# A change to a kernel

A Trainium2 kernel in raw Bass. Each change is traced through the code before it is run; then its result is given, and at the end why.

## The inputs

The reference program's inputs, by name, type and shape:

~~~text
L0_attn_x: float32 [8, 1024, 256]
L0_attn_W_in: float32 [256, 512]
L0_attn_b_in: float32 [512]
L0_attn_conv_w: float32 [256, 1, 4]
L0_attn_conv_b: float32 [256]
L0_attn_W_bc: float32 [256, 32]
L0_attn_b_bc: float32 [32]
L0_attn_W_dt: float32 [256, 256]
L0_attn_b_dt: float32 [256]
L0_attn_A_log: float32 [256, 16]
L0_attn_D: float32 [256]
L0_attn_W_out: float32 [256, 256]
L0_attn_b_out: float32 [256]
L0_attn_ln_g: float32 [256]
L0_attn_ln_b: float32 [256]
L0_ffn_gate_w: float32 [256, 8]
L0_ffn_w1: float32 [8, 256, 512]
L0_ffn_b1: float32 [8, 512]
L0_ffn_ln1_g: float32 [8, 512]
L0_ffn_ln1_b: float32 [8, 512]
L0_ffn_w2: float32 [8, 512, 256]
L0_ffn_b2: float32 [8, 256]
L0_ffn_ln_g: float32 [256]
L0_ffn_ln_b: float32 [256]
~~~

## The kernel

This version passes the check below. Parts that the changes do not touch are left out, as marked.

~~~python
import numpy as np
import concourse.bass as bass
from concourse import mybir
from contextlib import ExitStack, contextmanager
ALU = mybir.AluOpType
ACT = mybir.ActivationFunctionType
AX = mybir.AxisListType
F32 = mybir.dt.float32
BF16 = mybir.dt.bfloat16
I32 = mybir.dt.int32
BATCH, SEQ, DIM, STATE, TAPS = 8, 1024, 256, 16, 4
EXPERTS, HIDDEN = 8, 512
P = 128
EPS = 1e-5
KD = DIM // P
KH = HIDDEN // P
TOKENS = BATCH * SEQ
TILES = TOKENS // P
CHUNK = 512
TPC = CHUNK // P
CHUNKS = TOKENS // CHUNK
# ... lines 22 to 29 stand in the diff
BLOCKS = EXPERTS * REGION + IDLE_BLOCKS
GROUP = 8
TURNS = TILES // GROUP
PARTS = 3
BC = 2 * STATE
TASKS = ["ssm0", "ssm1", "gate0", "bc", "dt0", "dt1", "gate1", None]
CONV_TURN = TASKS.index("ssm1") + 1
# ... lines 37 to 43 stand in the diff
    def mark(self, ins):
        ins.then_inc(self.sem, 1)
        self.n += 1
    def wait(self):
        self.eng.wait_ge(self.sem, self.base + self.n)
# ... lines 49 to 55 left out
def build_program(nc, x, W_in, b_in, conv_w, conv_b, W_bc, b_bc, W_dt, b_dt, A_log, D_skip, W_out, b_out,
                  ln_g, ln_b, gate_w, w1, b1, ln1_g, ln1_b, w2, b2, fln_g, fln_b, out):
    x = x.rearrange("b t d -> (b t) d")
# ... lines 59 to 65 stand in the diff
    b2_parts_d = nc.dram_tensor("b2_parts_d", [PARTS, EXPERTS * DIM], BF16).ap()
    ctx = ExitStack()
    with ctx:
        def sb(name, shape, dt=F32):
            return ctx.enter_context(nc.sbuf_tensor(name, shape, dt))
# ... lines 71 to 75 left out
        w2_sb = sb("w2_sb", [P, EXPERTS, KH, DIM])
# ... lines 77 to 79 left out
        b2_rows = sb("b2_rows", [PARTS, EXPERTS, DIM], BF16)
# ... lines 81 to 85 left out
        b_in_sb = sb("b_in_sb", [P, 2 * KD])
        conv_w_sb = sb("conv_w_sb", [P, KD, TAPS])
        conv_b_sb = sb("conv_b_sb", [P, KD])
        b_dt_sb = sb("b_dt_sb", [P, KD])
        b_bc_sb = sb("b_bc_sb", [PARTS * BC, 1])
        A_sb = sb("A_sb", [P, KD, STATE])
        D_sb = sb("D_sb", [P, KD])
        diagD = sb("diagD", [P, KD, P])
        ident = sb("ident", [P, P])
        before = sb("before", [P, P])
        ones = sb("ones", [P, P])
        ones_bf = sb("ones_bf", [PARTS, P], BF16)
        pick = sb("pick", [PARTS * BC, STATE, P], BF16)
        eps_col = sb("eps_col", [P, 1])
        half_neg = sb("half_neg", [P, 1])
# ... lines 101 to 103 left out
        b_out_rep = sb("b_out_rep", [P, DIM])
        weight = sb("weight", [P, TILES, 2])
        place = sb("place", [P, TILES, 2], I32)
# ... lines 107 to 113 stand in the diff
            def take(self, *shape):
                n = int(np.prod(shape))
                v = self.tensor[:, self.at:self.at + n]
                self.at += n
                assert self.at <= self.size, (self.at, self.size)
                if len(shape) == 2:
                    return v.rearrange("p (a b) -> p a b", a=shape[0])
                if len(shape) == 3:
                    return v.rearrange("p (a b c) -> p a b c", a=shape[0], b=shape[1])
                return v
# ... lines 124 to 127 left out
        x_conv = scan_area.take(KD, CHUNK)
        dtx = scan_area.take(KD, CHUNK)
        gate_silu = [scan_area.take(KD, CHUNK)]
        dt_sb = [scan_area.take(KD, CHUNK)]
# ... lines 132 to 136 left out
        h_sb = scan_area.take(4, KD, CHUNK)
        scan_more = Carve(sb("more", [P, 7300]), 7300)
        B_rep = [scan_more.take(2, CHUNK) for _ in range(2)]
        xpad = scan_more.take(KD, TAPS - 1 + CHUNK)
        mid = scan_more.take(KD, CHUNK)
        gated = scan_more.take(KD, CHUNK)
        bc_f = scan_more.take(CHUNK)[0:PARTS * BC, :]
        bc_rest = scan_more.take(CHUNK)[0:PARTS * BC, :]
# ... lines 145 to 150 stand in the diff
        e_g0, e_g1, e_b0, e_b1 = (more_again.take(DIM) for _ in range(4))
        estats = [more_again.take(2, 2, 6) for _ in range(END_BUFS)]
# ... lines 153 to 162 left out
        expert_f, block_f = early.take(LOADED), early.take(LOADED)
# ... lines 164 to 172 left out
        result_row, region_shift, place_step = (results.take(TILES, 2) for _ in range(3))
        h_last = sb("h_last", [P, KD, STATE])
# ... lines 175 to 187 stand in the diff
        psY = pb("psY", [P, KD * CHUNK])
        psC = pb("psC", [P, 2 * CHUNK])
        psB = pb("psB", [P, CHUNK])
        psH = pb("psH", [P, HIDDEN])
        psT = pb("psT", [P, HIDDEN])
        psX = pb("psX", [P, HIDDEN])
        psTr = [psH, psT]
        names = """gate_zero w_small w_mamba w_ffn w_end biases_in pads_found pad_fill b_split b_split_out b_rows_in consts_pool zeros_ready
# ... lines 196 to 204 stand in the diff
        S = {n: sem(n) for n in names}
        block = ctx.enter_context(nc.Block())
# ... lines 207 to 216 left out
        for dst, src, n in ((b_in_sb, b_in, 2 * KD), (conv_b_sb, conv_b, KD), (b_dt_sb, b_dt, KD), (D_sb, D_skip, KD)):
# ... lines 218 to 233 left out
        def _(sp):
# ... lines 235 to 280 left out
            def store_tile(u):
                sp.wait_ge(S["y_copied"], u + 1)
                sp.dma_start(sorted_y[bass.ds(u * P, P), :], y_out[:, :]).then_inc(S["y_stored"], 16)
# ... lines 284 to 309 left out
            with sp.Fori(0, BATCH) as b:
                for half in range(2):
                    for pr in range(PAIRS):
# ... lines 313 to 321 left out
                        if pr == TASKS.index("gate1"):
                            sp.wait_ge(S["gate_ready"], 2 * c + 4)
                            load_chunk(c + 2)
            store_mamba(CHUNKS)
# ... lines 326 to 331 stand in the diff
            sp.wait_ge(S["exp_done"], CHUNKS * STATE + 2)
            sp.wait_ge(S["dbx_done"], CHUNKS * STATE + 2 + 2)
            for dst, src in end_loads:
                sp.dma_start(dst, src).then_inc(S["w_end"], 16)
# ... lines 336 to 355 left out
        def _(pool):
# ... lines 357 to 363 left out
            pool.affine_select(out=before[:, :], in_=before[:, :], compare_op=ALU.is_gt, fill=0.0, base=0,
                               pattern=[[1, P]], channel_multiplier=-1).then_inc(S["pool_consts"], 1)
            for r in range(PARTS):
                pool.wait_ge(S["pool_consts"], 5 + r)
                pool.affine_select(out=pick[:, :, :], in_=pick[:, :, :], compare_op=ALU.not_equal, fill=1.0,
                                   base=-(BC * r + STATE), pattern=[[-1, STATE], [0, P]], channel_multiplier=1
                                   ).then_inc(S["pool_consts"], 1)
            pool.memset(ones[:, :], 1.0).then_inc(S["pool_consts"], 1)
# ... lines 372 to 382 stand in the diff
            pool.wait_ge(S["pool_consts"], CONSTS - 1)
            pool.memset(not_first[:, :, 0:1], 0.0).then_inc(S["pool_consts"], 1)
# ... lines 385 to 392 left out
            pool.sem_inc(S["dbx_done"], 2)
            pool.wait_ge(S["scattered"], 16 * 2 * (TILES - FIRST))
            pool.memset(gate_silu[1], 0.0).then_inc(S["gate_zero"], 1)
            pool.memset(h_sb[:, 2:4], 0.0).then_inc(S["gate_zero"], 1)
            def inflow_of(s, n, k, g, chunk):
                par = n // 2 % 2
                pool.wait_ge(S[f"B_loaded{par}"], 16 * (chunk * (PAIRS // 2) + n // 4 + 1))
                pool.wait_ge(S["scan_done"], s + 2 - k)
                if n == 0:
# ... lines 402 to 412 stand in the diff
                for half in range(2):
                    for pr in range(PAIRS):
                        c = b * 2 + half
# ... lines 416 to 426 stand in the diff
            pool.wait_ge(S["dbx_done"], CHUNKS * STATE + 2 + 2)
            pool.wait_ge(S["w_end"], 16 * len(end_loads))
            pool.tensor_tensor(e_b0, e_b0, e_b1, ALU.add).then_inc(S["e_bias"], 1)
# ... lines 430 to 447 left out
        def _(act):
# ... lines 449 to 457 left out
            def exp_of(j):
                act.wait_ge(S["scores_ready"], j + 1)
                nc.scalar.activation(probs, scratch, ACT.Exp).then_inc(S["exp_ready"], 1)
# ... lines 461 to 480 left out
            with act.Fori(0, TURNS - 1) as j:
                root_of(j + 1)
# ... lines 483 to 489 stand in the diff
            nc.scalar.activation(A_sb[:, :, :], A_sb[:, :, :], ACT.Copy, scale=-1.0).then_inc(S["A_exp"], 1)
            act.wait_ge(S["A_exp"], 2)
            act.sem_inc(S["gelu_done"], 1)
            def decay_of(s, n, k, g, par):
                if n == 0:
                    act.wait_ge(S["dtx_ready"], g + 1)
                act.wait_ge(S["scan_done"], s + 1)
                for hd in range(KD):
                    e = nc.scalar.activation(decay[:, k, hd], dt_sb[par][:, hd], ACT.Exp, scale=A_sb[:, hd, n:n + 1])
# ... lines 499 to 527 stand in the diff
            def soft_exp(g):
                act.wait_ge(S["soft_taken"], 2 * g + 2)
                nc.scalar.activation(mid, mid, ACT.Exp, scale=-1.0).then_inc(S["soft_exp"], 1)
# ... lines 531 to 539 stand in the diff
            act.sem_inc(S["gate_done"], 1)
# ... lines 541 to 543 left out
            with act.Fori(0, BATCH) as b:
                for half in range(2):
                    for pr in range(PAIRS):
                        c = b * 2 + half
                        u = c * PAIRS + pr
                        s = c * STATE + pr * 2
                        g, ahead = c + 1, 1 - half
# ... lines 551 to 575 stand in the diff
                for t in range(2):
                    at = bass.ds((k * END_BUFS + off) * 2 + t, 1)
                    a = nc.scalar.activation(exn[q][:, t, :], ex[q][:, t, :], ACT.Identity, scale=rstd[:, at], bias=shift[:, at])
# ... lines 579 to 583 left out
            def normalise_sums(k, off):
                q = off % END_BUFS
                act.wait_ge(S["e_scale"], k * END_BUFS + off + 1)
                for t in range(2):
                    for l, v in enumerate((er0, er1)):
                        a = nc.scalar.activation(v[q][:, t, :], v[q][:, t, :], ACT.Identity,
                                                 scale=ers[q][:, t, l:l + 1], bias=enm[q][:, t, l:l + 1])
# ... lines 591 to 600 left out
            for p in range(PAIRS_E - END_BUFS, PAIRS_E):
# ... lines 602 to 604 left out
                    normalise_x(0, p + 2)
# ... lines 606 to 612 stand in the diff
            def logits_of(j, q):
# ... lines 614 to 646 left out
            pe.wait_ge(S["w_mamba"], W_MAMBA)
# ... lines 648 to 664 stand in the diff
                for k in range(KD):
                    nc.tensor.matmul(psH[:, :], ffn_xT[:, k, :], w1_sb[:, bass.ds(e, 1), k, :].rearrange("p o h -> p (o h)"),
# ... lines 667 to 679 stand in the diff
                    pe.wait_ge(S["bcp_ready"], g + 1)
# ... lines 681 to 697 stand in the diff
                m.then_inc(S[done], 1)
            def task(name, g):
                hd = int(name[-1]) if name[-1].isdigit() else 0
# ... lines 701 to 712 left out
                sem_of, count = {"ssm0": ("xpad_ready", 2 * g + 1), "ssm1": ("xpad_ready", 2 * g + 2),
                                 "gate0": ("gate_raw", 2 * g + 1), "gate1": ("gate_raw", 2 * g + 2),
                                 "bc": ("bc_taken", g + 1),
                                 "dt0": ("soft_taken", 2 * g + 1), "dt1": ("soft_taken", 2 * g + 2)}[name]
                pe.wait_ge(S[sem_of], count)
            def project_out(c):
                pe.wait_ge(S["y_gated"], c + 1)
                for q in range(TPC):
                    for k in range(KD):
                        m = nc.tensor.matmul(psY[:, q * DIM:(q + 1) * DIM], gated[:, k, q * P:(q + 1) * P], W_out_sb[:, k, :],
                                             start=(k == 0), stop=(k == KD - 1))
                m.then_inc(S["out_ready"], 1)
            order = ["ssm0", "ssm1", "gate0", "gate1", "bc", "dt0", "dt1"]
            for at, name in enumerate(order):
# ... lines 727 to 729 left out
                if name == "bc":
# ... lines 731 to 743 stand in the diff
                        c = b * 2 + half
                        u = c * PAIRS + pr
                        s = c * STATE + pr * 2
# ... lines 747 to 778 stand in the diff
            chain = Chain(dve, S["dve_chain"])
            one = lambda v, shape: v.to_broadcast(shape)
            def hold():
                V.memset(held[:, :], 0.0)
            for name, ahead in (("logits_taken", 1), ("norm_done", 1), ("scan_done", 2), ("hC_done", 2),
                                *((f"e_done{q}", 1) for q in range(END_BUFS))):
                dve.sem_inc(S[name], ahead)
# ... lines 786 to 792 left out
            def step(ins):
                chain.mark(ins)
                chain.wait()
# ... lines 796 to 889 left out
            def keep_last(u, n):
                buf = 2 * (n // 2 % 2)
                dve.wait_ge(S["scan_done"], 2 * u + 2 + 2)
                chain.mark(V.tensor_copy(h_last[:, :, n:n + 2].rearrange("p h n -> p n h"), h_sb[:, buf:buf + 2, :, CHUNK - 1]))
            def times_C(u, n, k, half):
                s = 2 * u + k
                h = h_sb[:, 2 * (n // 2 % 2) + k]
                dve.wait_ge(S["scan_done"], s + 2 + 1)
                if half == 0 and k == 0:
                    chain.wait()
                dve.wait_ge(S["repC_ready"], s + 1)
                V.tensor_tensor(h, h, psC[:, k * CHUNK:(k + 1) * CHUNK].rearrange("p (a t) -> p a t", a=1)
                                .to_broadcast([P, KD, CHUNK]), ALU.mult).then_inc(S["hC_done"], 1)
            def hidden_stats(u):
# ... lines 904 to 914 stand in the diff
                if zero:
# ... lines 916 to 938 stand in the diff
                V.tensor_tensor(mo_stage[:, :].rearrange("p (q d) -> p q d", q=TPC), psY[:, :].rearrange("p (q d) -> p q d", q=TPC),
                                b_out_rep[:, :].rearrange("p (q d) -> p q d", q=1).to_broadcast([P, TPC, DIM]), ALU.add
                                ).then_inc(S["mo_copied"], 1)
            def convolve(g, hd):
                dve.wait_ge(S["xpad_ready"], 2 * g + hd + 1)
                for t in range(TAPS):
                    src, w = xpad[:, hd, t:t + CHUNK], conv_w_sb[:, hd, t:t + 1]
                    if t == 0:
                        a = V.tensor_scalar(mid[:, hd], src, w, conv_b_sb[:, hd:hd + 1], ALU.mult, ALU.add)
                    else:
                        chain.wait()
                        a = V.scalar_tensor_tensor(mid[:, hd], src, w, mid[:, hd], ALU.mult, ALU.add)
                    if t == TAPS - 1 and hd == KD - 1:
# ... lines 952 to 968 stand in the diff
                chain.wait()
# ... lines 970 to 976 stand in the diff
            dve.wait_ge(S["w_small"], W_SMALL)
            for hd in range(KD):
# ... lines 979 to 993 stand in the diff
            step(V.tensor_tensor(row_base[:, :], row_next[:, :], row_base[:, :], ALU.subtract))
# ... lines 995 to 1001 left out
            step(V.tensor_tensor(slot_cmp[0:1], slots[0:1, :].rearrange("p (t o) -> p t o", o=1).to_broadcast(shape),
# ... lines 1003 to 1015 stand in the diff
            chain.wait()
            chain.mark(V.tensor_scalar(region_shift, result_row, float(REGION * P), None, ALU.is_ge))
            chain.wait()
            chain.mark(V.tensor_scalar(region_shift, region_shift, skipped[:, 0:1], None, ALU.mult))
            chain.wait()
# ... lines 1021 to 1028 left out
            chain.wait()
            chain.mark(V.tensor_scalar(result_row, result_row, float(LAG * P), None, ALU.add))
            chain.wait()
            V.tensor_copy(place_y[:, :, :], result_row).then_inc(S["results_placed"], 1)
            dve.wait_ge(S["results_placed"], 1)
# ... lines 1034 to 1040 stand in the diff
                        for pr in range(PAIRS):
                            c = b * 2 + half
                            u = c * PAIRS + pr
                            g, ahead = c + 1, 1 - half
                            scan_of(u, pr * 2, 0, half)
# ... lines 1046 to 1076 stand in the diff
            two = lambda v: v.rearrange("p (o d) -> p o d", o=1).to_broadcast([P, 2, DIM])
# ... lines 1078 to 1144 left out
        args.append(nc.dram_tensor(name, a.shape, _mybir.dt.from_np(a.dtype), kind="ExternalInput").ap())
# ... lines 1146 to 1149 left out
~~~

## The check

Each version is built for the chip and then run in the instruction-level simulator with its race detector on. The run must end, and the outputs must be finite and agree with the reference within bounds. A version can fail by a data race, a semaphore race, a deadlock, NaN or inf, wrong values, a read of memory that it has not written, or a refusal by the build. The simulator fills memory that was never written with NaN and refuses most reads of bytes that still belong to an earlier tile. The race detector takes semaphore waits and drains, with what follows from them, as order. Queue order serves between TensorE's matmuls and transposes, except in the row-tile case below; on another engine it does not order a compute instruction's write after an earlier compute instruction's read, whatever the distance. It also counts as data races, when nothing orders them, two engines on one PSUM bank and 32-partition quadrant, reads included; two matmuls from different row tiles of one tiling mode into one bank and quadrant; and two Pool instructions in which different Q7 cores both read or both write the same 16 partitions, the cores being counted from each operand's start partition. A wait on an engine's compute instruction covers its earlier compute instructions. Most reads of SBUF or PSUM bytes last written under another tensor's name are refused, padding included.

## Change 1, to the kernel above

~~~diff
--- before.py
+++ after.py
@@ -22,8 +22,9 @@
 PAIRS = STATE // 2
 SORTED = 2 * TILES + EXPERTS
 LAG = 2
+AHEAD = 1
 REGION = TILES + 1
-FFN_TURNS = SORTED + LAG
+FFN_TURNS = SORTED
 MAMBA_TURNS = CHUNKS * PAIRS
 LOADED = FFN_TURNS + 2
 IDLE_BLOCKS = LOADED - 2 * TILES
@@ -37,7 +38,7 @@
 GATE_TURN = 3
 DT_TAKEN = TASKS.index("dt1") + 1
 END_BUFS = 4
-CONSTS = 23
+CONSTS = 22
 class Chain:
     def __init__(self, eng, sem):
         self.eng, self.sem, self.base, self.n = eng, sem, 0, 0
@@ -59,7 +60,7 @@
     out = out.rearrange("b t d -> (b t) d")
     xnT_d = nc.dram_tensor("xnT_d", [CHUNKS + 2, P, KD * CHUNK], F32).ap()
     sorted_x = nc.dram_tensor("sorted_x", [BLOCKS * P, DIM], F32).ap()
-    sorted_y = nc.dram_tensor("sorted_y", [FFN_TURNS * P, DIM], F32).ap()
+    sorted_y = nc.dram_tensor("sorted_y", [(FFN_TURNS + LAG) * P, DIM], F32).ap()
     mamba_d = nc.dram_tensor("mamba_d", [TOKENS + CHUNK, DIM], F32).ap()
     B_rows_d = nc.dram_tensor("B_rows_d", [CHUNKS + 1, STATE, CHUNK], F32).ap()
     b1_parts_d = nc.dram_tensor("b1_parts_d", [PARTS, EXPERTS * HIDDEN], BF16).ap()
@@ -107,7 +108,7 @@
         place_y = sb("place_y", [P, TILES, 2], I32)
         pad_row = sb("pad_row", [1, EXPERTS], I32)
         row_of = sb("row_of", [1, LOADED], I32)
-        expert_of = sb("expert_of", [1, LOADED + LAG], I32)
+        expert_of = sb("expert_of", [1, LOADED + AHEAD], I32)
         class Carve:
             def __init__(self, tensor, size):
                 self.tensor, self.size, self.at = tensor, size, 0
@@ -145,6 +146,7 @@
         bc_parts = [scan_more.take(CHUNK // 2)[0:PARTS * BC, :].bitcast(BF16) for _ in range(2)]
         bc_mid = scan_more.take(CHUNK // 2)[0:PARTS * BC, :].bitcast(BF16)
         mo_stage = sb("mo_stage", [P, KD * CHUNK])
+        y_sb = sb("y_sb", [P, TPC, DIM])
         end_area = Carve(area, TILES * DIM)
         ex, emo, ey1, ey2, exn, er0, er1, eo = ([end_area.take(2, DIM) for _ in range(END_BUFS)] for _ in range(8))
         more_again = Carve(scan_more.tensor, 7300)
@@ -175,13 +177,13 @@
         xin = sb("xin", [P, DIM])
         ffn_xT = sb("ffn_xT", [P, KD, P])
         h_norm = sb("h_norm", [P, HIDDEN])
-        h_T = sb("h_T", [P, KH, P])
+        h_T = sb("h_T", [P, 2, KH, P])
         y_out = sb("y_out", [P, DIM])
         stats = sb("stats", [P, GROUP, 6])
         turn_mv = sb("turn_mv", [P, GROUP, 2])
         hstats = sb("hstats", [P, 6])
         hmv = sb("hmv", [P, 2])
-        hve = sb("hve", [P, 1])
+        hln = sb("hln", [P, 1])
         held = sb("held", [P, 1])
         hrs = sb("hrs", [P, 1])
         tiles_of, tiles_end, skipped = (sb(f"te{i}", [P, EXPERTS]) for i in range(3))
@@ -196,9 +198,9 @@
             zero_fill x_in ve_ready sqrt_ready xn_ready tr_ready T_copied logits_done xT_store0 xT_store1
             scores_ready exp_ready chosen_ready counts_ready logits_taken placed xn_kept tables_ready results_placed scattered_first scattered dve_chain A_exp diag_ready
             xT_loaded ssm_ready gate_ready xpad_free xpad_ready gate_raw gate_done conv_ready xc_ready bc_ready
-            bc_taken dt_ready bcp_ready soft_taken soft_exp soft_ready dtx_ready seed_done B_stored B_loaded0 B_loaded1 repC_ready
-            exp_done dbx_done scan_done hC_done sum_done y_gated out_ready mo_copied mo_stored
-            xin_loaded xin_T xT_copied h_ready bn_done var_ready ve_h rstd_ready norm_done hT_done gelu_done
+            bc_taken bc_rest_ready bc_mid_ready dt_ready bcp_ready soft_taken soft_exp soft_ready dtx_ready seed_done B_stored B_loaded0 B_loaded1 repC_ready
+            exp_done dbx_done scan_done hC_done sum_done y_taken yT_ready y_gated out_ready mo_copied mo_stored
+            xin_loaded xin_T xT_copied h_ready bn_done var_ready hln_ready rstd_ready norm_done hT_done gelu_done
             y_ready y_copied y_stored pool_consts
             e_bias e_xb e_mamba exn_ready e_chain e_var e_sqrt e_scale e_norm""".split()
         names += [f"{n}{q}" for n in ("ex_in", "ey_in", "e_done", "e_store") for q in range(END_BUFS)]
@@ -326,6 +328,8 @@
             with sp.Fori(MAMBA_TURNS, FFN_TURNS) as u:
                 load_tile(u + 2)
                 store_tile(u)
+            for u in range(FFN_TURNS, FFN_TURNS + LAG):
+                store_tile(u)
             sp.wait_ge(S["xin_loaded"], 16 * LOADED)
             sp.wait_ge(S["xT_loaded"], 16 * (CHUNKS + 2))
             sp.wait_ge(S["mo_stored"], 16 * (CHUNKS + 1) + 16)
@@ -372,11 +376,10 @@
             pool.memset(ones_bf[:, :], 1.0).then_inc(S["pool_consts"], 1)
             pool.memset(eps_col[:, :], EPS).then_inc(S["pool_consts"], 1)
             pool.memset(half_neg[:, :], -0.5).then_inc(S["pool_consts"], 1)
-            pool.memset(h_norm[:, :], 0.0).then_inc(S["pool_consts"], 1)
-            pool.memset(h_T[:, :, :], 0.0).then_inc(S["pool_consts"], 1)
+            pool.memset(h_T[:, :, :, :], 0.0).then_inc(S["pool_consts"], 1)
             pool.memset(ones_e, 1.0).then_inc(S["pool_consts"], 1)
             pool.memset(not_first, 1.0).then_inc(S["pool_consts"], 1)
-            pool.memset(expert_of[:, 0:LAG], 0).then_inc(S["pool_consts"], 1)
+            pool.memset(expert_of[:, 0:AHEAD], 0).then_inc(S["pool_consts"], 1)
             for v, step in ((iota_e[:, :], 1), (iota_tile[:, :], P), (slots, 1), (row_next, REGION * P), (row_base, REGION * P)):
                 pool.iota(v, pattern=[[step, v.shape[1]]], base=0, channel_multiplier=0,
                           allow_small_or_imprecise_dtypes=True).then_inc(S["pool_consts"], 1)
@@ -402,11 +405,6 @@
                     pool.wait_ge(S["dtx_ready"], g + 1)
                 pool.tensor_tensor(inflow[:, k], dtx, B_rep[par][:, k].rearrange("p (a t) -> p a t", a=1).to_broadcast([P, KD, CHUNK]),
                                    ALU.mult).then_inc(S["dbx_done"], 1)
-            def rstd_of(u):
-                pool.wait_ge(S["var_ready"], u + 1)
-                pool.tensor_tensor(hve[:, :], hmv[:, 1:2], eps_col[:, :], ALU.add).then_inc(S["ve_h"], 1)
-                pool.wait_ge(S["ve_h"], u + 1)
-                pool.tensor_tensor(hrs[:, :], hve[:, :], half_neg[:, :], ALU.pow).then_inc(S["rstd_ready"], 1)
             for k in range(2):
                 inflow_of(k, k, k, 0, 0)
             with pool.Fori(0, BATCH) as b:
@@ -416,11 +414,8 @@
                         s = c * STATE + pr * 2
                         chunk = c + (pr + 1) // PAIRS
                         inflow_of(s + 2, (pr * 2 + 2) % STATE, 0, c + 1, chunk)
-                        rstd_of(c * PAIRS + pr)
                         inflow_of(s + 3, (pr * 2 + 3) % STATE, 1, c + 1, chunk)
-            with pool.Fori(MAMBA_TURNS, FFN_TURNS) as u:
-                rstd_of(u)
-            pool.wait_ge(S["y_stored"], 16 * FFN_TURNS + 16)
+            pool.wait_ge(S["y_stored"], 16 * (FFN_TURNS + LAG) + 16)
             pool.wait_ge(S["mo_stored"], 16 * (CHUNKS + 1) + 16)
             pool.wait_ge(S["xT_loaded"], 16 * (CHUNKS + 2))
             pool.wait_ge(S["exp_done"], CHUNKS * STATE + 2)
@@ -483,7 +478,6 @@
                 exp_of(j)
                 copy_T(j + 1)
                 keep(j + 1)
-            exp_of(TURNS - 1)
             act.wait_ge(S["w_small"], W_SMALL)
             nc.scalar.activation(A_sb[:, :, :], A_sb[:, :, :], ACT.Exp).then_inc(S["A_exp"], 1)
             act.wait_ge(S["A_exp"], 1)
@@ -499,29 +493,68 @@
                 e.then_inc(S["exp_done"], 1)
             def copy_xT(t):
                 act.wait_ge(S["xin_T"], t + 1)
+                if isinstance(t, int) and t == 0:
+                    act.wait_ge(S["y_ready"], 1)
+                else:
+                    act.wait_ge(S["y_ready"], t)
+                    act.wait_ge(S["h_ready"], t)
                 nc.scalar.activation(ffn_xT[:, :, :], psX[:, 0:KD * P].rearrange("p (k t) -> p k t", k=KD), ACT.Copy
                                      ).then_inc(S["xT_copied"], 1)
-            def copy_y(u, src=psX):
+            def copy_y(u):
                 act.wait_ge(S["y_ready"], u + 1)
                 act.wait_ge(S["y_stored"], u * 16 + 16)
-                nc.scalar.activation(y_out[:, :], src[:, 0:DIM], ACT.Copy).then_inc(S["y_copied"], 1)
-            def expert(u):
-                return act.value_load(expert_of[0:1, bass.ds(u - 1 + LAG, 1)], min_val=0, max_val=EXPERTS - 1)
-            def gelu(u, e):
-                act.wait_ge(S["y_ready"], u + 1)
+                nc.scalar.activation(y_out[:, :], psX[:, DIM:2 * DIM], ACT.Copy).then_inc(S["y_copied"], 1)
+            def expert(t):
+                return act.value_load(expert_of[0:1, bass.ds(t + AHEAD, 1)], min_val=0, max_val=EXPERTS - 1)
+            def hidden_root(u):
+                act.wait_ge(S["var_ready"], u + 1)
+                nc.scalar.activation(hln[:, :], hmv[:, 1:2], ACT.Ln, bias=eps_col[:, 0:1]).then_inc(S["hln_ready"], 1)
+                act.wait_ge(S["hln_ready"], u + 1)
+                nc.scalar.activation(hrs[:, :], hln[:, :], ACT.Exp, scale=-0.5).then_inc(S["rstd_ready"], 1)
+            def gelu(u, buf, e):
                 act.wait_ge(S["hT_done"], u + 1)
                 for k in range(KH):
-                    a = nc.scalar.activation(h_T[:, k, :], psT[:, k * P:(k + 1) * P], ACT.Gelu,
+                    a = nc.scalar.activation(h_T[:, buf, k, :], psT[:, k * P:(k + 1) * P], ACT.Gelu,
                                              scale=g1_T[:, bass.ds(e * KH + k, 1)], bias=be1_T[:, bass.ds(e * KH + k, 1)])
                 a.then_inc(S["gelu_done"], 1)
-            def take_dt(hd, g, par):
-                act.wait_ge(S["dt_ready"], 2 * g + hd + 1)
-                nc.scalar.activation(mid[:, hd], psB[:, :], ACT.Abs, bias=b_dt_sb[:, hd:hd + 1])
-                nc.scalar.activation(dt_sb[par][:, hd], psB[:, :], ACT.Relu, bias=b_dt_sb[:, hd:hd + 1]
-                                     ).then_inc(S["soft_taken"], 1)
+            def with_exp():
+                nc.scalar.preload_act_table_set("natural_log_exp_and_others")
+            def with_gelu():
+                nc.scalar.preload_act_table_set("gelu_and_others")
+            def take(name, g, par):
+                hd = int(name[-1]) if name[-1].isdigit() else 0
+                if name[:3] == "ssm":
+                    act.wait_ge(S["ssm_ready"], 2 * g + hd + 1)
+                    act.wait_ge(S["xpad_free"], g + 1)
+                    nc.scalar.activation(xpad[:, hd, TAPS - 1:], psB[:, :], ACT.Identity, bias=b_in_sb[:, hd:hd + 1]
+                                         ).then_inc(S["xpad_ready"], 1)
+                elif name[:4] == "gate":
+                    act.wait_ge(S["gate_ready"], 2 * g + hd + 1)
+                    nc.scalar.activation(gate_silu[par][:, hd], psB[:, :], ACT.Identity, bias=b_in_sb[:, KD + hd:KD + hd + 1]
+                                         ).then_inc(S["gate_raw"], 1)
+                elif name == "bc":
+                    if not isinstance(g, int):
+                        act.wait_ge(S["B_stored"], 16 * g)
+                    act.wait_ge(S["bc_ready"], g + 1)
+                    nc.scalar.activation(bc_f, psB[0:PARTS * BC, :], ACT.Identity, bias=b_bc_sb[:, 0:1])
+                    nc.scalar.activation(bc_parts[par], psB[0:PARTS * BC, :], ACT.Identity, bias=b_bc_sb[:, 0:1]
+                                         ).then_inc(S["bc_taken"], 1)
+                elif name[:2] == "dt":
+                    act.wait_ge(S["dt_ready"], 2 * g + hd + 1)
+                    nc.scalar.activation(mid[:, hd], psB[:, :], ACT.Abs, bias=b_dt_sb[:, hd:hd + 1])
+                    nc.scalar.activation(dt_sb[par][:, hd], psB[:, :], ACT.Relu, bias=b_dt_sb[:, hd:hd + 1]
+                                         ).then_inc(S["soft_taken"], 1)
+            def bc_middle(g, par):
+                act.wait_ge(S["bc_rest_ready"], g + 1)
+                nc.scalar.activation(bc_mid, bc_rest, ACT.Copy)
+                nc.scalar.activation(bc_parts[par][BC:2 * BC, :], bc_rest[BC:2 * BC, :], ACT.Copy).then_inc(S["bc_mid_ready"], 1)
             def conv_silu(g):
                 act.wait_ge(S["conv_ready"], g + 1)
                 nc.scalar.activation(x_conv, mid, ACT.Silu).then_inc(S["xc_ready"], 1)
+            def copy_sum(c):
+                act.wait_ge(S["sum_done"], c * PAIRS + 2)
+                nc.scalar.activation(y_sb[:, :, :], psY[:, :].rearrange("p (q d) -> p q d", q=TPC), ACT.Copy
+                                     ).then_inc(S["y_taken"], 1)
             def gate_silu_of(g, par):
                 act.wait_ge(S["gate_raw"], 2 * g + 2)
                 nc.scalar.activation(gate_silu[par], gate_silu[par], ACT.Silu).then_inc(S["gate_done"], 1)
@@ -531,9 +564,17 @@
             def soft_ln(g):
                 act.wait_ge(S["soft_exp"], g + 1)
                 nc.scalar.activation(mid, mid, ACT.Ln, bias=1.0).then_inc(S["soft_ready"], 1)
+            for name in ("ssm0", "ssm1"):
+                take(name, 0, 0)
+            exp_of(TURNS - 1)
+            for name in ("gate0", "gate1"):
+                take(name, 0, 0)
             conv_silu(0)
-            take_dt(0, 0, 0)
-            take_dt(1, 0, 0)
+            with_exp()
+            take("bc", 0, 0)
+            bc_middle(0, 0)
+            take("dt0", 0, 0)
+            take("dt1", 0, 0)
             soft_exp(0)
             soft_ln(0)
             act.wait_ge(S["gate_zero"], 2)
@@ -551,25 +592,41 @@
                         state = [(pr * 2 + 2 + k) % STATE for k in range(2)]
                         par = half if pr < PAIRS - 1 else ahead
                         e = expert(u)
-                        if TASKS[pr - 1] in ("dt0", "dt1"):
-                            take_dt(int(TASKS[pr - 1][-1]), g, ahead)
+                        if pr == 0:
+                            copy_sum(c)
+                        if pr > 0 and TASKS[pr - 1] is not None:
+                            take(TASKS[pr - 1], g, ahead)
                         decay_of(s + 2, state[0], 0, g, par)
-                        copy_y(u)
                         decay_of(s + 3, state[1], 1, g, par)
+                        hidden_root(u)
                         copy_xT(u + 1)
+                        if pr == TASKS.index("bc") + 1:
+                            bc_middle(g, ahead)
                         if pr == DT_TAKEN:
                             soft_exp(g)
                             soft_ln(g)
-                        gelu(u, e)
+                        with_gelu()
+                        copy_y(u)
+                        gelu(u, pr % 2, e)
                         if pr == CONV_TURN:
                             act.wait_ge(S["seed_done"], g + 1)
                             conv_silu(g)
                         if pr == GATE_TURN:
                             gate_silu_of(c, half)
-            with act.Fori(MAMBA_TURNS, FFN_TURNS) as u:
-                copy_xT(u + 1)
-                copy_y(u, psC)
-                gelu(u, expert(u))
+                        with_exp()
+            copy_sum(CHUNKS)
+            with act.Fori(0, (FFN_TURNS - MAMBA_TURNS) // 2) as j:
+                for k in range(2):
+                    u = MAMBA_TURNS + j * 2 + k
+                    e = expert(u)
+                    copy_xT(u + 1)
+                    hidden_root(u)
+                    with_gelu()
+                    copy_y(u)
+                    gelu(u, k, e)
+                    with_exp()
+            for u in range(FFN_TURNS, FFN_TURNS + LAG):
+                copy_y(u)
             def normalise_x(k, off):
                 q, n = off % END_BUFS, k + off // END_BUFS
                 act.wait_ge(S[f"ex_in{q}"], 32 * (n + 1))
@@ -606,7 +663,7 @@
                 normalise_sums(0, p)
         @block.tensor
         def _(pe):
-            for name, ahead in (("tr_ready", 1), ("sum_done", 1)):
+            for name, ahead in (("tr_ready", 1), ("sum_done", 2)):
                 pe.sem_inc(S[name], ahead)
             pe.wait_ge(S["pool_consts"], CONSTS)
             pe.wait_ge(S["w_small"], W_SMALL)
@@ -648,17 +705,21 @@
             pe.wait_ge(S["diag_ready"], KD)
             def transpose_x(t):
                 pe.wait_ge(S["xin_loaded"], 16 * (t + 1))
+                if not (isinstance(t, int) and t == 0):
+                    pe.wait_ge(S["xT_copied"], t)
+                if not (isinstance(t, int) and t < 2):
+                    pe.wait_ge(S["y_copied"], t - 1)
                 for k in range(KD):
                     m = nc.tensor.transpose(psX[:, k * P:(k + 1) * P], xin[:, k * P:(k + 1) * P], ident[:, :])
                 m.then_inc(S["xin_T"], 1)
             def transpose_h(u):
-                pe.wait_ge(S["norm_done"], u + 1)
+                pe.wait_ge(S["norm_done"], u + 1 + 1)
                 pe.wait_ge(S["gelu_done"], u + 1)
                 for k in range(KH):
                     m = nc.tensor.transpose(psT[:, k * P:(k + 1) * P], h_norm[:, k * P:(k + 1) * P], ident[:, :])
                 m.then_inc(S["hT_done"], 1)
             def expert(t):
-                return pe.value_load(expert_of[0:1, bass.ds(t + LAG, 1)], min_val=0, max_val=EXPERTS - 1)
+                return pe.value_load(expert_of[0:1, bass.ds(t + AHEAD, 1)], min_val=0, max_val=EXPERTS - 1)
             def up(t, e):
                 pe.wait_ge(S["xT_copied"], t + 1)
                 pe.wait_ge(S["norm_done"], t + 1)
@@ -667,13 +728,13 @@
                                      start=(k == 0), stop=False)
                 nc.tensor.matmul(psH[:, :], ones_bf[:, :], b1_rows[:, bass.ds(e, 1), :].rearrange("p o h -> p (o h)"),
                                  start=False, stop=True).then_inc(S["h_ready"], 1)
-            def down(u, e, dst=psX):
-                pe.wait_ge(S["xT_copied"], u + 1)
-                pe.wait_ge(S["gelu_done"], u + 1)
+            def down(u, buf, e):
+                pe.wait_ge(S["y_copied"], u + 1 + 1)
+                pe.wait_ge(S["gelu_done"], u + 1 + 1)
                 for k in range(KH):
-                    nc.tensor.matmul(dst[:, 0:DIM], h_T[:, k, :], w2_sb[:, bass.ds(e, 1), k, :].rearrange("p o d -> p (o d)"),
+                    nc.tensor.matmul(psX[:, DIM:2 * DIM], h_T[:, buf, k, :], w2_sb[:, bass.ds(e, 1), k, :].rearrange("p o d -> p (o d)"),
                                      start=(k == 0), stop=False)
-                nc.tensor.matmul(dst[:, 0:DIM], ones_bf[:, :], b2_rows[:, bass.ds(e, 1), :].rearrange("p o d -> p (o d)"),
+                nc.tensor.matmul(psX[:, DIM:2 * DIM], ones_bf[:, :], b2_rows[:, bass.ds(e, 1), :].rearrange("p o d -> p (o d)"),
                                  start=False, stop=True).then_inc(S["y_ready"], 1)
             def spread_C(s, n, k, par, g):
                 if n == 0:
@@ -681,17 +742,31 @@
                 pe.wait_ge(S["hC_done"], s + 1)
                 nc.tensor.matmul(psC[:, k * CHUNK:(k + 1) * CHUNK], pick[:, n, :], bc_parts[par],
                                  start=True, stop=True).then_inc(S["repC_ready"], 1)
-            def add_up(u, before):
-                pe.wait_ge(S["hC_done"], 2 * u + 2)
+            def add_up(u, buf):
                 for k in range(2):
+                    pe.wait_ge(S["hC_done"], 2 * u + k + 1 + 2)
                     for hd in range(KD):
-                        m = nc.tensor.matmul(psY[:, hd * CHUNK:(hd + 1) * CHUNK], ident[:, :], h_sb[:, 2 * before + k, hd],
-                                             start=False, stop=True, skip_group_check=True)
+                        for q in range(TPC):
+                            m = nc.tensor.matmul(psY[:, q * DIM + hd * P:q * DIM + (hd + 1) * P],
+                                                 h_sb[:, 2 * buf + k, hd, q * P:(q + 1) * P], ident[:, :],
+                                                 is_transpose=True, start=False, stop=True, skip_group_check=True)
                 m.then_inc(S["sum_done"], 1)
-            def seed():
+            def seed(c):
+                if c is not None:
+                    pe.wait_ge(S["mo_copied"], c + 1)
+                for q in range(TPC):
+                    for hd in range(KD):
+                        m = nc.tensor.matmul(psY[:, q * DIM + hd * P:q * DIM + (hd + 1) * P], x_conv[:, hd, q * P:(q + 1) * P],
+                                             diagD[:, hd, :], start=(q * DIM % CHUNK == 0 and hd == 0), stop=True,
+                                             skip_group_check=True)
+                m.then_inc(S["seed_done"], 1)
+            def transpose_sum(c):
+                pe.wait_ge(S["y_taken"], c + 1)
                 for hd in range(KD):
-                    m = nc.tensor.matmul(psY[:, hd * CHUNK:(hd + 1) * CHUNK], diagD[:, hd, :], x_conv[:, hd], start=True, stop=True)
-                m.then_inc(S["seed_done"], 1)
+                    for q in range(TPC):
+                        m = nc.tensor.transpose(psY[:, hd * CHUNK + q * P:hd * CHUNK + (q + 1) * P],
+                                                y_sb[:, q, hd * P:(hd + 1) * P], ident[:, :])
+                m.then_inc(S["yT_ready"], 1)
             def project(dst, weights, src, done):
                 for k in range(KD):
                     m = nc.tensor.matmul(dst, weights[k], src[:, k], start=(k == 0), stop=(k == KD - 1))
@@ -731,13 +806,19 @@
                     ranks(TURNS - 1)
             wait_taken("dt1", 0)
             pe.wait_ge(S["tables_ready"], 1)
-            seed()
-            spread_C(0, 0, 0, 0, 0)
+            seed(None)
+            for k in range(2):
+                spread_C(k, k, k, 0, 0)
             transpose_x(0)
+            for k in range(KD):
+                m = nc.tensor.transpose(psX[:, DIM + k * P:DIM + (k + 1) * P], xin[:, k * P:(k + 1) * P], ident[:, :])
+            m.then_inc(S["y_ready"], 1)
             pe.wait_ge(S["w_ffn"], W_FFN)
             pe.wait_ge(S["b_rows_in"], 32)
             up(0, expert(0))
+            transpose_x(1)
             pe.wait_ge(S["gate_zero"], 2)
+            transpose_sum(0)
             with pe.Fori(0, BATCH) as b:
                 for half in range(2):
                     for pr in range(PAIRS):
@@ -747,32 +828,39 @@
                         g, ahead = c + 1, 1 - half
                         state = [(pr * 2 + 2 + k) % STATE for k in range(2)]
                         par = half if pr < PAIRS - 1 else ahead
-                        e_down, e_up = expert(u - LAG), expert(u + 1)
-                        down(u, e_down)
+                        e_down, e_up = expert(u - 1), expert(u + 1)
                         transpose_h(u)
-                        spread_C(s + 1, pr * 2 + 1, 1, half, g)
-                        pe.wait_ge(S["y_copied"], u + 1)
-                        transpose_x(u + 1)
-                        if pr == 1:
-                            pe.wait_ge(S["mo_copied"], c + 1)
-                            seed()
-                        add_up(u, 1 - pr % 2)
-                        spread_C(s + 2, state[0], 0, par, g)
+                        up(u + 1, e_up)
+                        if pr == 0:
+                            for k in range(2):
+                                spread_C(s + 2 + k, state[k], k, par, g)
+                            project_out(c)
+                        if pr == PAIRS - 1:
+                            add_up(u, pr % 2)
                         if TASKS[pr] is not None:
                             wait_taken(TASKS[pr - 1] if pr else "gate1", g if pr else c)
                             task(TASKS[pr], g)
                         if pr == 0:
-                            project_out(c)
-                        up(u + 1, e_up)
-            add_up(MAMBA_TURNS, 1)
+                            seed(c)
+                        else:
+                            for k in range(2):
+                                spread_C(s + 2 + k, state[k], k, par, g)
+                        transpose_x(u + 2)
+                        if pr == PAIRS - 1:
+                            transpose_sum(c + 1)
+                        down(u - 1, (pr + 1) % 2, e_down)
+                        if pr != PAIRS - 1:
+                            add_up(u, pr % 2)
             project_out(CHUNKS)
-            with pe.Fori(MAMBA_TURNS, FFN_TURNS) as u:
-                e_down, e_up = expert(u - LAG), expert(u + 1)
-                transpose_x(u + 1)
-                transpose_h(u)
-                pe.wait_ge(S["y_copied"], u)
-                down(u, e_down, dst=psC)
-                up(u + 1, e_up)
+            with pe.Fori(0, (FFN_TURNS - MAMBA_TURNS) // 2) as j:
+                for k in range(2):
+                    u = MAMBA_TURNS + j * 2 + k
+                    e_down, e_up = expert(u - 1), expert(u + 1)
+                    transpose_h(u)
+                    up(u + 1, e_up)
+                    transpose_x(u + 2)
+                    down(u - 1, 1 - k, e_down)
+            down(FFN_TURNS - 1, 1, expert(FFN_TURNS - 1))
         @block.vector
         def _(dve):
             V = nc.vector
@@ -904,11 +992,12 @@
                 dve.wait_ge(S["h_ready"], u + 1)
                 V.bn_stats(hstats[:, :], psH[:, :]).then_inc(S["bn_done"], 1)
                 dve.wait_ge(S["bn_done"], u + 1)
-            def hidden_aggregate():
+                hold()
                 V.bn_aggr(hmv[:, :], hstats[:, :]).then_inc(S["var_ready"], 1)
             def hidden_norm(u):
                 dve.wait_ge(S["rstd_ready"], u + 1)
-                dve.wait_ge(S["hT_done"], u + 1)
+                if not (isinstance(u, int) and u == 0):
+                    dve.wait_ge(S["hT_done"], u)
                 V.tensor_scalar(h_norm[:, :], psH[:, :], hmv[:, 0:1], hrs[:, 0:1], ALU.subtract, ALU.mult
                                 ).then_inc(S["norm_done"], 1)
             def pad_left(zero):
@@ -916,23 +1005,6 @@
                     V.memset(xpad[:, :, 0:TAPS - 1], 0.0).then_inc(S["xpad_free"], 1)
                 else:
                     V.tensor_copy(xpad[:, :, 0:TAPS - 1], xpad[:, :, CHUNK:]).then_inc(S["xpad_free"], 1)
-            def take(name, g, par):
-                if name in ("ssm0", "ssm1"):
-                    hd = int(name[-1])
-                    dve.wait_ge(S["ssm_ready"], 2 * g + hd + 1)
-                    dve.wait_ge(S["xpad_free"], g + 1)
-                    V.tensor_scalar(xpad[:, hd, TAPS - 1:], psB[:, :], b_in_sb[:, hd:hd + 1], None, ALU.add
-                                    ).then_inc(S["xpad_ready"], 1)
-                elif name in ("gate0", "gate1"):
-                    hd = int(name[-1])
-                    dve.wait_ge(S["gate_ready"], 2 * g + hd + 1)
-                    V.tensor_scalar(gate_silu[par][:, hd], psB[:, :], b_in_sb[:, KD + hd:KD + hd + 1], None, ALU.add
-                                    ).then_inc(S["gate_raw"], 1)
-                elif name == "bc":
-                    if not isinstance(g, int):
-                        dve.wait_ge(S["B_stored"], 16 * g)
-                    dve.wait_ge(S["bc_ready"], g + 1)
-                    V.tensor_scalar(bc_f, psB[0:PARTS * BC, :], b_bc_sb[:, 0:1], None, ALU.add).then_inc(S["bc_taken"], 1)
             def copy_mo(c):
                 dve.wait_ge(S["out_ready"], c + 1)
                 dve.wait_ge(S["mo_stored"], c * 16 + 16)
@@ -952,17 +1024,14 @@
                         a.then_inc(S["conv_ready"], 1)
                     else:
                         chain.mark(a)
-            def split_bc(g, par):
-                parts = bc_parts[par]
+            def bc_residue(g, par):
                 dve.wait_ge(S["bc_taken"], g + 1)
-                chain.mark(V.tensor_copy(parts, bc_f))
-                chain.wait()
-                chain.mark(V.tensor_tensor(bc_rest, bc_f, parts, ALU.subtract))
-                chain.wait()
-                chain.mark(V.tensor_copy(bc_mid, bc_rest))
-                chain.wait()
-                chain.mark(V.tensor_copy(parts[BC:2 * BC, :], bc_mid[BC:2 * BC, :]))
-                V.tensor_tensor(parts[2 * BC:, :], bc_rest[2 * BC:, :], bc_mid[2 * BC:, :], ALU.subtract).then_inc(S["bcp_ready"], 1)
+                V.tensor_tensor(bc_rest, bc_f, bc_parts[par], ALU.subtract).then_inc(S["bc_rest_ready"], 1)
+            def bc_lowest(g, par):
+                dve.wait_ge(S["bc_rest_ready"], g + 1)
+                dve.wait_ge(S["bc_mid_ready"], g + 1)
+                V.tensor_tensor(bc_parts[par][2 * BC:, :], bc_rest[2 * BC:, :], bc_mid[2 * BC:, :], ALU.subtract
+                                ).then_inc(S["bcp_ready"], 1)
             def finish_dt(g, par):
                 dve.wait_ge(S["soft_ready"], g + 1)
                 chain.mark(V.tensor_tensor(dt_sb[par], dt_sb[par], mid, ALU.add))
@@ -970,7 +1039,7 @@
                 dve.wait_ge(S["dbx_done"], g * STATE + 2)
                 V.tensor_tensor(dtx, dt_sb[par], x_conv, ALU.mult).then_inc(S["dtx_ready"], 1)
             def gate(c, par):
-                dve.wait_ge(S["sum_done"], c * PAIRS + 2)
+                dve.wait_ge(S["yT_ready"], c + 1)
                 dve.wait_ge(S["gate_done"], c + 1)
                 V.tensor_tensor(gated, psY[:, :].rearrange("p (a t) -> p a t", a=KD), gate_silu[par], ALU.mult
                                 ).then_inc(S["y_gated"], 1)
@@ -979,15 +1048,10 @@
                 V.tensor_scalar(diagD[:, hd, :], ident[:, :], D_sb[:, hd:hd + 1], None, ALU.mult).then_inc(S["diag_ready"], 1)
             dve.wait_ge(S["scattered_first"], 16 * 2 * FIRST)
             pad_left(True)
-            for name in ("ssm0", "ssm1"):
-                take(name, 0, 0)
             for hd in range(KD):
                 convolve(0, hd)
             scores(TURNS - 1)
-            take("gate0", 0, 0)
-            take("gate1", 0, 0)
             choices(TURNS - 1)
-            take("bc", 0, 0)
             places(TURNS - 1)
             step(V.scalar_tensor_tensor(shift[:, :], mean_var[:, :, 0], -1.0, rstd[:, :], ALU.mult, ALU.mult))
             V.tensor_copy(pad_row[:, :], row_next[0:1, :]).then_inc(S["pads_found"], 1)
@@ -1003,13 +1067,14 @@
                                  along(tiles_end), ALU.is_ge))
             step(V.tensor_reduce(expert_f[0:1, :], slot_cmp[0:1], AX.X, ALU.add))
             step(V.tensor_scalar(expert_f[0:1, :], expert_f[0:1, :], float(EXPERTS - 1), None, ALU.min))
-            step(V.tensor_copy(expert_of[:, LAG:], expert_f[0:1, :]))
+            step(V.tensor_copy(expert_of[:, AHEAD:], expert_f[0:1, :]))
             step(V.tensor_tensor(slot_cmp[0:1], slot_cmp[0:1], along(skipped), ALU.mult))
             step(V.tensor_reduce(block_f[0:1, :], slot_cmp[0:1], AX.X, ALU.add))
             step(V.tensor_tensor(block_f[0:1, :], block_f[0:1, :], slots[0:1, :], ALU.add))
             step(V.tensor_scalar(block_f[0:1, :], block_f[0:1, :], float(P), None, ALU.mult))
             V.tensor_copy(row_of[:, :], block_f[0:1, :]).then_inc(S["tables_ready"], 1)
-            split_bc(0, 0)
+            bc_residue(0, 0)
+            bc_lowest(0, 0)
             chain.mark(V.tensor_scalar(skipped[:, :], skipped[:, :], float(P), None, ALU.mult))
             chain.wait()
             chain.mark(V.tensor_copy(result_row, place[:, :, :]))
@@ -1034,7 +1099,7 @@
             finish_dt(0, 0)
             dve.wait_ge(S["seed_done"], 1)
             dve.wait_ge(S["scattered"], 16 * 2 * (TILES - FIRST))
-            PER_CHUNK = KD * TAPS - 1 + 4 + 1
+            PER_CHUNK = KD * TAPS - 1 + 1
             with dve.Fori(0, BATCH) as b:
                 with chain.turn(b, BATCH, 2 * PER_CHUNK + PAIRS):
                     for half in range(2):
@@ -1046,31 +1111,27 @@
                             scan_of(u, pr * 2 + 1, 1, half)
                             if half == 0:
                                 keep_last(u, pr * 2)
-                            if pr > 0 and TASKS[pr - 1] is not None:
-                                take(TASKS[pr - 1], g, ahead)
                             hidden_stats(u)
                             if pr == 1:
                                 copy_mo(c)
+                            if pr == TASKS.index("bc") + 1:
+                                bc_residue(g, ahead)
                             times_C(u, pr * 2, 0, half)
+                            times_C(u, pr * 2 + 1, 1, half)
+                            hidden_norm(u)
                             if pr == 0:
+                                gate(c, ahead)
                                 pad_left(ahead == 0)
                             if pr in (CONV_TURN - 1, CONV_TURN):
                                 convolve(g, pr - CONV_TURN + 1)
-                            hidden_aggregate()
-                            times_C(u, pr * 2 + 1, 1, half)
-                            if pr == 0:
-                                gate(c, ahead)
-                            hidden_norm(u)
                             if pr == TASKS.index("bc") + 1:
-                                split_bc(g, ahead)
+                                bc_lowest(g, ahead)
                             if pr == DT_TAKEN:
                                 finish_dt(g, ahead)
             gate(CHUNKS, 1)
             copy_mo(CHUNKS)
             with dve.Fori(MAMBA_TURNS, FFN_TURNS) as u:
                 hidden_stats(u)
-                hold()
-                hidden_aggregate()
                 hidden_norm(u)
             dve.wait_ge(S["w_end"], 16 * len(end_loads))
             e_chain = Chain(dve, S["e_chain"])
~~~

### Trace

1. Hunks in order.
- `AHEAD = 1`; `FFN_TURNS = SORTED` = 136 (TILES 64, EXPERTS 8), formerly 138. MAMBA_TURNS = 16·8 = 128. LOADED = 138.
- CONSTS 23 to 22; `sorted_y` keeps 138 blocks; `expert_of` is [1,139].
- New `y_sb` [P,4,256] f32, 4 KiB per partition; `h_T` doubles (+2 KiB); `hve` becomes `hln`.
- New semaphores: bc_rest_ready, bc_mid_ready, hln_ready, y_taken, yT_ready; ve_h goes.
- SP: two more `store_tile`. Pool: h_norm memset and `rstd_of` removed.
- ACT: takes over `take`, rstd by Ln/Exp, table preloads, `copy_sum`.
- PE: add_up by transposes that accumulate, transposed psY layout, `transpose_sum`, down one turn late, psX split in halves.
- DVE: takes removed, bc split shared with ACT, `gate` waits yT_ready.

2. Constants. One Pool memset (h_norm) leaves and none arrives, so CONSTS 22 agrees. The wait `pool_consts >= CONSTS - 1` before `not_first` follows the same count. h_norm is first written by `hidden_norm(0)` and read by `transpose_h(0)`, which waits `norm_done >= 2`; norm_done has a head start of 1, so this is after the first norm. Closed.

3. Stores. `store_tile(u)` waits `y_copied >= u+1`. `copy_y(u)` runs for u = 0..137, 138 in all. The down for the copies: the prologue adds 1 to y_ready with the transpose into psX[:, DIM:2*DIM], then down(u-1) for u = 0..135, then down(135): 1+136+1 = 138. The copy for u waits y_ready >= u+1, so copy 0 is the filler, copy 1 is down(-1), copy 2 is down(0). Tile t's result goes to block t+2, which is LAG. Closed.

4. down(u-1) at u=0: `e_down = expert(-1)` reads index 0, zeroed by the Pool memset. It uses buffer (0+1)%2 = 1, zeroed. `gelu_done >= u'+2` with u' = -1 needs 1, the head start. At turn u: down(u-1) needs gelu_done >= u+1, so gelu(u-1) done. gelu(u) writes buffer pr%2 while down(u-1) reads the other. gelu(u) over down(u-2): copy_y(u) waits y_ready >= u+1, which counts the filler plus downs -1..u-2: 1 + u = u+1. So down(u-2) is done. Closed.

5. down's wait: `y_copied >= u'+2` = u+1, so copy_y(u) done before down(u-1) overwrites the upper half of psX. ACT's copy_y(u) runs at turn u. No cycle: copy_y(u) needs down(u-2), from the previous PE turn. The final down(135) needs y_copied 137, meaning copy_y(136), after the ACT loop; that needs y_ready 137 = down(134). Closed. copy_y(u) also needs y_stored >= 16u+16; with `zero_fill`-like seed unseen, the old form was identical.

6. psX is one bank (512 fp32). Question: do PE writes to one half meet ACT reads of the other? transpose_x(t) waits xT_copied >= t and y_copied >= t-1. transpose_x(u+2) at turn u: xT_copied >= u+2 (copy_xT(u+1)), y_copied >= u+1 (copy_y(u)). Then down(u-1), queue order on PE. ACT's next reads: copy_xT(u+2) at turn u+1 waits `xin_T >= u+3`, `y_ready >= u+2` (1 + downs -1..u-1 = u+2), and `h_ready >= u+2`: up(0..u+1). So it starts after down(u-1). copy_y(u+1) needs y_ready u+2, after copy_xT in ACT order or, in the tail, copy_xT first too. xin_T >= 1 and y_ready >= 1 cover turn 0; copy_xT(0) is in an unprinted prologue line, and `y_ready>=1` covers the filler transpose. transpose_x(1) waits xT_copied 1. copy_xT(1): y_ready >= 1, h_ready >= 1, xin_T >= 2. Closed: no concurrent access.

7. has_written in psX: transposes with start clear the bank's bits while down accumulates. transpose_x(u+2) precedes down(u-1) in the queue; down's group is contiguous. Data of the other half are kept. Closed.

8. ffn_xT: copy_xT(u+1) overwrites what up(u) reads; it waits h_ready >= u+1, so up(u) is done. up(u+1) writes psH after `norm_done >= u+2`, which is norm(u) done with the head start. transpose_h(u) precedes up(u+1) and waits norm_done >= u+2 too. hidden_norm(u) overwriting h_norm waits hT_done >= u: transposes 0..u-1. Closed.

9. ACT order against PE at turn u. ACT: take, decays, hidden_root(u) [var_ready], copy_xT(u+1), copy_y(u), gelu(u) [hT_done u+1]. PE: transpose_h(u), up(u+1) [xT_copied u+2], the task and the spreads (spreads first only at pr=0), transpose_x(u+2) [y_copied u+1], down. copy_xT(u+1) needs xin_T u+2 from turn u-1 and h_ready u+1, turn u-1. DVE: hidden_norm(u) needs times_C(u) needing repC_ready 2u+1 and 2u+2, from the previous turn's spreads. Closed. `take(TASKS[pr-1])` at turn pr needs the PE task of turn pr-1. For gate1 (pr=6), take at pr=7; at pr=0 next chunk PE's `wait_taken("gate1", c)` has gate_raw 2c+2; take at pr=7 of chunk c-1 with g=c. Closed.

10. psY. At pr=0 of chunk c: project_out(c) waits y_gated c+1, which needs gate(c) at DVE pr=0, needing yT_ready c+1 from transpose_sum(c), end of the previous chunk. transpose_sum(c) waits `y_taken >= c+1`, from copy_sum(c), ACT pr=0 of chunk c, but PE issues transpose_sum(c) at the end of turn pr=7 of chunk c-1, before down(u-1). ACT to reach turn 0 of chunk c must complete gelu(u) of turn 7, needing transpose_h(u) only, and copy_y(u) needing y_ready u+1, from down(u-2). Then `copy_sum` waits sum_done >= 8c+2: head start 2 plus add_ups through turn 8c-1. At pr=7 add_up precedes the spreads and transpose_sum(c+1). For that, hC_done is needed from DVE times_C, before any block. No cycle.

11. add_up accumulation. `is_transpose=True, start=False`: question whether the transpose adds. For 1- or 2-byte outputs the Trainium skill's PSUM page says it never accumulates; that is stated for such elements, while fp32 transposes are said to set the bit. h_sb is fp32, identity fp32. The fp32 form without `first_mm` thus is governed by has_written, set by the seed. The seed's start flag: `q*DIM % CHUNK == 0 and hd == 0`, q=0 and 2, once per bank, the two banks of psY; others overwrite with cleared bits. This suits the layout [q, d]. The page does not say outright that an fp32 transpose adds, but its never-accumulate clause is limited to narrow elements. Open as a small risk.

12. Order of sums and seed. At chunk c, pr=0: seed(c) waits mo_copied c+1, from copy_mo(c) at DVE pr=1. DVE pr=1 scans before copy_mo, needing dbx and decay of turn 1: decay_of(s+2) is issued on ACT at turn 0, and its gating scan_done is DVE. hidden_stats(u=1) needs h_ready 2 = up(1), issued at PE turn 0 before the seed. times_C comes after copy_mo at turn 1. Spreads at turn 0 need hC_done s+3, s+4: with head start 2, both times_C of turn 0, which DVE issues before gate. copy_mo(c) needs out_ready c+1, project_out before the seed. DVE at turn 0: hidden_norm(0) needs rstd_ready from ACT hidden_root, before copy_xT. Closed. ACT turn 0 does not need seed, copy_y(u) needs down(u-2). Turn 1 for ACT: take ssm0 needs task of turn 0, issued before seed. decay for turn 2 needs scan_done of turn 1. fine.

13. seed(0 chunk) is `seed(None)` then transpose_sum(0); in chunk c the seed(c) at pr=0 seeds g=c+1? x_conv at pr=0 of chunk c still holds chunk c: conv_silu(g) runs at CONV_TURN and waits seed_done g+1 = c+2, met by seed(None)+c+1. So seed(c) seeds chunk c with x_conv of c. And seed(None) before transpose_sum(0) seeds a dummy, discarded by gate(0), mo row 0. Chunk c's sums are turns 0..7, add_up(u) following seed at turn 0. Good. sum_done at copy_sum(0): 0·8+2 = head start 2, already met. Question: does copy_sum(0) then wait for seed(None)? It reads psY that PE's seed writes. The ACT prologue before the loop does decay with dtx_ready >= 1, but dtx is DVE: finish_dt(0) waits `dbx_done`, soft_ready; `seed_done` is waited on only after it, before the DVE loop. decay_of(k,...,g=0) waits dtx_ready 1 and scan_done. ACT's prologue also runs copy_xT(0), presumed in lines 541 to 543; copy_xT(0) waits xin_T >= 1, and transpose_x(0) is after seed on the PE queue, and matmuls complete in order. So seed(None) is covered. copy_sum(0) is then ordered.

14. copy_sum(c) waiting 8c+2 counts: add_ups before chunk c number 8c. Exact. Then transpose_sum overwrites psY in place, after y_taken; transposes carry start, clearing bits, non-accumulating. gate reads. project_out writes psY after y_gated; its groups per q contiguous. y_sb overwritten by copy_sum(c+1), whose sum_done follows transpose_sum(c). Closed.

15. add_up's hC waits: `2u+k+1+2`, head start 2, matches; h_sb reuse by scans at turn u+2 lies in unprinted `scan_of`. sum_done's head start rose from 1 to 2, consistent with each sum now belonging to its own turn: old add_up(u) was of turn u-1. At pr=7 keep order: add_up(7) before transpose_sum. Old count u+2 with head 1 gave add_up(0..u), i.e. turns to u-1; new: head 2 plus add_ups 0..u-1 = u+2, turns to u-1. Same guarantee if lines are unchanged.

16. bc path. ACT take bc: bc_f and bc_parts from psB with bc_taken on the second. B_stored protects bc_f. bc_parts[par] rewritten at bc turn while spread_C of old chunk in the same parity? par = ahead, used two chunks earlier; PE's bc task follows. bc_middle reads bc_rest, writes bc_mid, and parts rows BC..2BC. DVE bc_residue read parts before; waits bc_rest_ready. Rows 32..63, start partition 32 legal. bc_lowest waits bc_mid_ready. bcp_ready per g. bc_rest overwrite next g by DVE follows bc_mid_ready. bc_mid by ACT at g+1 waits bc_rest_ready g+2, after lowest in DVE. At turn 4, ACT bc_middle precedes gelu; DVE bc_residue precedes times_C and hidden_norm. DVE residue needs take bc on ACT turn 4, first. Closed. SP's B store after bc_taken: the first ACT write precedes the second, covered.

17. hmv/hrs/hln: bn_aggr(u+1) writes hmv after DVE's norm(u) read, and ACT read of hmv(u) done since rstd_ready was waited. DVE's own read-then-write of hmv: norm(u) read, then bn_aggr(u+1) after waiting `h_ready >= u+2`: up(u+1) waits norm_done u+2, so norm(u) is complete. hln: ACT Ln(u+1) over Exp(u)'s read; var_ready u+2 follows norm(u), which follows rstd_ready. hrs likewise. Closed. hstats: bn_stats(u+1) over aggr's read follows too.

18. Prologue deadlock: ACT takes ssm before `exp_of(TURNS-1)`. DVE convolve(0) needs xpad_ready, then scores. ACT ssm0 needs PE ssm task, xpad_free from DVE pad_left, before. PE's order ssm0, ssm1, gate0, gate1, bc; ranks(TURNS-1) sits near bc. ACT exp_of needs scores, DVE after convolve. gate takes follow; DVE choices needs exp_ready, given. conv_silu(0), bc, bc_middle needs bc_rest_ready from DVE, after `tables_ready`, after places(TURNS-1), which need PE ranks at bc's place. PE bc requires gate1 taken: ACT provides. PE dt0 needs conv xc_ready and bc_taken. dt0 and dt1 then taken after bc_middle. DVE tables do not need dt. PE waits dt1 and tables. Closed; `mid` by conv_silu(0) read before dt Abs writes it, order on ACT: the dt matmul depends on xc_ready, so dt_ready covers it.

19. mid in the loop: dt Abs at turn 5 for dt0 over soft reads of the previous; conv_silu is at turn 2. take(dt0) waits dt_ready, whose PE task follows xc_ready presumably in unprinted lines. soft_exp waits soft_taken 2g+2. gate_silu write by ACT take gate0 at turn 3 for par ahead: previously read by gate(c, ahead) at DVE turn 0. Is ACT ordered after it? gate(c) gives y_gated, project_out, then the PE gate0 task, gate_ready. Closed. First psB reads by ACT in place of DVE: two engines no longer share psB, except PE by wait_taken.

20. Final loop: bn_aggr after hold. FFN tail 8 turns even, k 0/1 buffers: u=128 gives buf 0, down(127, 1). transpose_x(u+2) up to 137 = LOADED-1; up(136) in turn 135 uses expert_of index 137 < 139. h_ready 137; copy_xT(136) fine. Ends with transpose_x(137) and no xT copy; xin loads: `load_tile(u+2)` u to 135 loads 137, waiting xin_T unseen. SP order: load_tile(u+2) then store_tile(u), no blocking since transpose_x(u+1) is a turn earlier. end loads come after exp_done etc. `e_*` in scan_more overlays B_rep, whose reads the printed `dbx_done` wait covers. PE's last copy_sum reads only psY and y_sb. Closed as printed.

21. Space: y_sb 4096 + h_T 2048 bytes added, hve swapped for hln; the total cannot be formed. `preload_act_table_set` names match the sets the Trainium skill lists; Abs, Relu, Identity, Copy are fillers in both, Silu merely loads another. Ln accuracy near EPS is mild.

22. Weighing: no fault stands. The riskiest access is psX shared by transpose_x, down and ACT copies, closed by `act.wait_ge(S["y_ready"], t)` with `h_ready`. Remaining risks are the fp32 transpose accumulation and unprinted counts. Forecast: it passes.

Verdict before the run: it passes the check (chance of passing: 73 in 100).

### Result

The version failed with a data race.

~~~text
RaceCondition: Single-core race (core 0)
WRITE(xin) without proper synchronization with prior op READ(xin) which is PE instruction #299, but this WRITE is only synchronized with PE instructions through #298. The current op is SDMA packets on HWDGE queue of SP (qSPDynamicHW) engines 0,1,2,3,4,5,6,7,8,9,10,11,12,13,14,15 (#55 on engine 0).
Prior Instruction I-4453 :  PE Matmult out=[dt.float32@psX_set+256:[[512, 128], [1, 128]]] in=[dt.float32@ident_set:[[128, 128], [1, 128]], dt.float32@xin_set:[[256, 128], [1, 128]]] start_tensor_calc=True stop_tensor_calc=True is_transpose=True tile_size=(128, 128) tile_position=(0, 0) 
Current Instruction I-279 :  SP DMACopy out=[dt.float32@xin_set:[[256, 128], [1, 256]], R64[SP_bcreg0_lo:SP_bcreg0_hi]] in=[dt.float32@sorted_x_set:R[SP_tmp_277][[256, 128], [1, 256]], R64[SP_bcreg0_lo:SP_bcreg0_hi]] queue=qSPDynamicHW mode=Copy oob_is_err=True cce_op=AluOpType.bypass single_packet=False ant_dge_precooked=True  update:S[xin_loaded]+=16
~~~

## Trying a fix

The pending write is an SP load into `xin` (I-279, from `sorted_x`), likely tile 1. The unordered read is PE #299, I-4453: its output `psX_set+256` is `psX[:, DIM:DIM + P]`, the first filler transpose after `transpose_x(0)`. The last transpose of `transpose_x(0)` raises `xin_T`; that is PE #298, where the load's order ends, likely by a wait for `xin_T` at 1. The change added two filler reads of `xin` behind that increment, and they raise only `y_ready`. Either the load must wait for them, or they must not read `xin`. The filler's values go only to block 0 of `sorted_y`, below the `LAG` offset, so any finite source serves. `ident` is constant and already covered by `pool_consts`, so no new wait is needed. The other printed `xin` reads end in `xin_T`.

~~~diff
--- before.py
+++ after.py
@@ -812,5 +812,5 @@
             transpose_x(0)
             for k in range(KD):
-                m = nc.tensor.transpose(psX[:, DIM + k * P:DIM + (k + 1) * P], xin[:, k * P:(k + 1) * P], ident[:, :])
+                m = nc.tensor.transpose(psX[:, DIM + k * P:DIM + (k + 1) * P], ident[:, :], ident[:, :])
             m.then_inc(S["y_ready"], 1)
             pe.wait_ge(S["w_ffn"], W_FFN)
~~~

With `ident` as the source, the last reader of tile 0 is the transpose that raises `xin_T`, so the load's order covers every read. `y_ready`, the bank use and all counts stay the same, and `psX` still receives finite data. No space is added. The run stopped in the prologue, so later faults may still show: the accumulating fp32 transposes in `add_up`, and waits in left-out lines. Passing is more likely than not. Chance of passing: 69 in 100.

The patched version passed the check.

The pass confirms that removing the filler's reads of `xin` clears the race and that no later fault was hidden behind it in the simulator; the patched version was not run on a chip. It cures the fault, adding no wait and giving up no part of the change. The tile number and the wait on `xin_T` were guesses at left-out lines, marked likely. Moving the filler before `transpose_x(0)`, with a wait on `xin_loaded`, would be another place to mend; that was not run.

## Why change 1 failed

The rule is the check's: a wait on an engine's compute instruction covers its earlier compute instructions, never later ones. In the kernel before the change the printed prologue had no read of `xin` after `transpose_x(0)`, so the increment inside `transpose_x` marked the last reader.

On a chip the overlap is also unordered, but a torn filler likely costs nothing, since result rows are moved up by `float(LAG * P)`. Lines of that address computation are left out, and no chip run shows it.

The trace in hindsight. Step 3 counted the filler as "the prologue adds 1 to y_ready with the transpose into psX" and checked only its destination and its increment. Its source was never examined. Step 6 likewise treated the filler only as a write to psX, and step 1 did not list it.

Step 20 did turn to `xin`, noting "waiting xin_T unseen", but only for the last trips. The extra reader stood in the prologue. The printed order suffices for the suspicion: `m.then_inc(S["xin_T"], 1)` stands inside `transpose_x`, before the new loop, whose only signal is `y_ready`.

Step 22's "no fault stands" was therefore false. Step 20 also misnames `copy_sum`: it belongs to ACT, and it writes `y_sb`; the failure does not turn on that. The risk left open in step 11, fp32 transposes that accumulate in psY, stands unchanged in the patched version, so the simulator accepts it; that settles nothing about the chip.

To carry over. When a change adds an instruction, even a filler, check its inputs as well as its output: if it reads a reloaded buffer after the instruction that signals the buffer free, a reload that waits only for that signal is not ordered after the read.
